# A change to a kernel

A Trainium2 kernel in raw Bass. Each change is traced through the code before it is run; then its result is given, and at the end why.

## The inputs

The reference program's inputs, by name, type and shape:

~~~text
x: float32 [16, 256, 128]
ctx_1024: float32 [16, 64, 128]
fside_BxSxS2_0: float32 [16, 256, 64]
mask_BxS2_ik0: int32 [16, 64]
mask_1x1xSxS2_ik0: int32 [1, 1, 256, 64]
mask_SxS2_bk1: bool [256, 64]
mask_BxS2_bf0: bool [16, 64]
g_xattn: float32 [4]
g_ffn: float32 [4]
L0_xattn_Wq_w: float32 [128, 128]
L0_xattn_Wq_b: float32 [128]
L0_xattn_Wk_w: float32 [128, 128]
L0_xattn_Wk_b: float32 [128]
L0_xattn_Wv_w: float32 [128, 128]
L0_xattn_Wv_b: float32 [128]
L0_xattn_Wo_w: float32 [128, 128]
L0_xattn_Wo_b: float32 [128]
L0_ffn_gate_w: float32 [8, 128]
L0_ffn_W1: float32 [8, 128, 512]
L0_ffn_b1: float32 [8, 512]
L0_ffn_W2: float32 [8, 512, 128]
L0_ffn_b2: float32 [8, 128]
L0_ffn_sW1: float32 [128, 512]
L0_ffn_sb1: float32 [512]
L0_ffn_sW2: float32 [512, 128]
L0_ffn_sb2: float32 [128]
L1_xattn_w_q: float32 [128, 128]
L1_xattn_b_q: float32 [128]
L1_xattn_w_k: float32 [128, 128]
L1_xattn_b_k: float32 [128]
L1_xattn_w_v: float32 [128, 128]
L1_xattn_b_v: float32 [128]
L1_xattn_w_o: float32 [128, 128]
L1_xattn_b_o: float32 [128]
L1_ffn_weight: float32 [128, 128]
L2_xattn_Wq: float32 [128, 128]
L2_xattn_bq: float32 [128]
L2_xattn_Wk: float32 [128, 128]
L2_xattn_bk: float32 [128]
L2_xattn_Wv: float32 [128, 128]
L2_xattn_bv: float32 [128]
L2_xattn_Wo: float32 [128, 128]
L2_xattn_bo: float32 [128]
L2_ffn_w_gate: float32 [128, 16]
L2_ffn_w_noise: float32 [128, 16]
L2_ffn_W1: float32 [16, 128, 256]
L2_ffn_b1: float32 [16, 256]
L2_ffn_W2: float32 [16, 256, 128]
L2_ffn_b2: float32 [16, 128]
L3_xattn_Wq: float32 [128, 128]
L3_xattn_bq: float32 [128]
L3_xattn_Wk: float32 [128, 128]
L3_xattn_bk: float32 [128]
L3_xattn_Wv: float32 [128, 128]
L3_xattn_bv: float32 [128]
L3_xattn_Wo: float32 [128, 128]
L3_xattn_bo: float32 [128]
L3_ffn_switch_w: float32 [128, 8]
L3_ffn_switch_b: float32 [8]
L3_ffn_w1: float32 [8, 128, 512]
L3_ffn_b1: float32 [8, 512]
L3_ffn_w2: float32 [8, 512, 128]
L3_ffn_b2: float32 [8, 128]
~~~

## The kernel

This version passes the check below. Parts that the changes do not touch are left out, as marked.

~~~python
from contextlib import ExitStack
import numpy as np
import concourse.bass as bass
from concourse import mybir
ALU = mybir.AluOpType
ACT = mybir.ActivationFunctionType
AXX = mybir.AxisListType.X
AXXY = mybir.AxisListType.XY
F32 = mybir.dt.float32
I32 = mybir.dt.int32
U32 = mybir.dt.uint32
U8 = mybir.dt.uint8
P = 128
B, S, SK, D = 16, 256, 64, 128
NH, DK = 16, 8
NT = B * S // P
CH = 4
NC = NT // CH
CT = CH * P
QT = S // P
GH = 4
NG = NH // GH
NP = NH // 2
LAYERS = 4
E0, F0 = 8, 512
CHOICES = (2, 1)
HT = NT // 2
HALF = tuple(-(-(c * HT + E0 - 1) // (2 * CH)) * 2 * CH for c in CHOICES)
GROUPS = tuple(2 * tiles // CH for tiles in HALF)
ROWS = max(HALF) * P
E2, F2 = 4, 256
EPS = 1e-5
NEG = -float(2 ** 100)
LAST = 8
class Count:
    def __init__(self, sem, base):
        self.sem, self.base = sem, base
# ... lines 38 to 48 stand in the diff
        self.up, self.act = up, act
# ... lines 50 to 56 stand in the diff
def build(nc, ins, out, sorted_x, sorted_y):
    ctx = ExitStack()
    with ctx:
        def sb(name, shape, dt=F32):
            return ctx.enter_context(nc.sbuf_tensor(name, shape, dt))
        def pb(name, shape=(P, 512)):
            return ctx.enter_context(nc.psum_tensor(name, list(shape), F32))
        def sem(name):
            return ctx.enter_context(nc.semaphore(name))
        x = sb("x", [P, NT, D])
        xnT = sb("xnT", [P, NT * P])
        ctxT = sb("ctxT", [P, (B + 1) * SK])
        ident = sb("ident", [P, P])
        hmask = sb("hmask", [P, GH, SK])
        wat = sb("wat", [P, LAYERS, 4, D])
        bqk = sb("bqk", [P, LAYERS, 2])
        bvh = sb("bvh", [P, LAYERS, D])
        bo = sb("bo", [1, LAYERS, D])
        ones1 = sb("ones1", [1, P])
        tg = sb("tg", [P, 2 * LAYERS])
        bias1 = sb("bias1", [P, B, QT, SK])
        bias2 = sb("bias2", [P, QT, SK])
        bias3 = sb("bias3", [P, B, QT, SK])
        mk1 = sb("mk1", [P, B, SK], I32)
        mk2 = sb("mk2", [P, QT, SK], I32)
        mk3 = sb("mk3", [P, QT, SK], U8)
        kp3 = sb("kp3", [P, B, SK], U8)
        pen3 = sb("pen3", [P, QT, SK])
# ... lines 85 to 88 left out
        gw = sb("gw", [P, 2, E0])
        swb = sb("swb", [P, E0])
        w21 = sb("w21", [P, E2, F2])
        w22 = sb("w22", [P, E2, F2 // P, D])
        b21 = sb("b21", [P, E2, F2 // P])
        b22 = sb("b22", [P, E2, D])
        b2c = sb("b2c", [P, D])
        gc2 = sb("gc2", [P, E2])
        wq4 = sb("wq4", [P, D])
        wab = sb("wab", [P, 4])
        wtn = sb("wtn", [P, 2, D])
        mmean = sb("mmean", [P, P])
        st = sb("st", [P, NT, 6])
        mean = sb("mean", [P, NT])
        vr = sb("vr", [P, 4, NT])
        xn = sb("xn", [P, 2, CH, D])
        xrows = sb("xrows", [P, NT, D])
        czero = sb("czero", [P, 2, 3, SK])
        qTs = sb("qTs", [P, 2, S])
        kblk = sb("kblk", [P, 2, GH, SK])
        vblk = sb("vblk", [P, 2, NP, 4 * DK])
        sbs = sb("sbs", [P, 2, NH * SK])
# ... lines 111 to 117 stand in the diff
        xs = sbs[:, 0, :].rearrange("p (s n) -> p s n", s=2)
        hT = sp[:].rearrange("p j n -> p (j n)").rearrange("p (s f n) -> p s f n", s=2, f=F0 // P)
        wcopy = sp[:].rearrange("p j (w f n) -> p j w f n", w=2, f=F0 // P)
        b1copy = sb("b1copy", [P, CH, F0 // P])
        b2copy = sb("b2copy", [P, 2, CH, D])
        xg = sbs[:, 0, :].rearrange("p (s n) -> p s n", s=2)
        xgT = sbs[:, 1, :].rearrange("p (s n) -> p s n", s=2)
        hs = pT[:, 0].rearrange("p a q -> p (a q)").rearrange("p (s f n) -> p s f n", s=2, f=F0 // P)
        yb = pT[:, 1].rearrange("p a q -> p (a q)").rearrange("p (s n) -> p s n", s=2)
        pen1, pkp = (xrows[:, k * NT // 4:(k + 1) * NT // 4, :].rearrange("p t d -> p (t d)").rearrange("p (b k) -> p b k", b=B) for k in range(2))
        fetched = xrows
        xstage = sb("xstage", [P, 2, CH, D])
        tri = sb("tri", [P, P])
        onesm = sb("onesm", [P, P])
        zeros = sb("zeros", [P, CT])
        pTf = pT[:].rearrange("p s a q -> p (s a q)")
        rt = pTf[:, 0:5 * NT * E0].rearrange("p (k t e) -> p k t e", k=5, t=NT)
        upto = pTf[:, 5 * NT * E0:8 * NT * E0].rearrange("p (k h t e) -> p k h t e", k=2, h=2, e=E0)
        tsum = sb("tsum", [P, 2, 2, E0 // 2 + E0])
        first_row = sb("first_row", [P, NT])
        tile_no = sb("tile_no", [1, max(GROUPS) * CH])
        ended = b2copy[0:1].rearrange("p s t d -> p (s t d)")[:, 0:max(GROUPS) * CH * E0].rearrange("p (n e) -> p n e", e=E0)
# ... lines 140 to 148 left out
        psM = pb("psM")
        psO = pb("psO", (P, 2, 512))
        ld = {n: sem("ld_" + n) for n in "x ctx const attw mask ffn0 ffn1 ffn2 ffn3 gate zero".split()}
# ... lines 152 to 155 left out
        router = dict(zip((1, 7), stages("router", dict(xs=NC, kept=NC), 2)))
        LN = [Stage(**ln[n], **router.get(n, {})) for n in range(2 * LAYERS)]
        att = stages("att", ATT_STEPS, LAYERS)
        added = [{}] + stages("att", KEYS_STEPS, LAYERS - 1)
        AT = [Stage(**att[l], **added[l]) for l in range(LAYERS)]
        FF = [Stage(**stages(f"ffn{n}", dict.fromkeys(names.split(), 0), 1)[0])
# ... lines 162 to 179 left out
        block = ctx.enter_context(nc.Block())
        def x_done(n):
            l, ffn = divmod(n, 2)
            if not ffn:
                return AT[l].x(NT)
            return FF[l].x({0: 2 * NC, 1: NC, 2: NC * (E2 + 1), 3: NC}[l])
        def tile_of(b, qt):
            return b * QT + qt
# ... lines 188 to 211 left out
        def _(sp_):
            sp_.dma_start(x[:], ins["x"].rearrange("(t p) d -> p t d", p=P)).then_inc(ld["x"], 16)
            sp_.dma_start(ctxT[:, 0:B * SK], ins["ctxT"]).then_inc(ld["ctx"], 16)
            sp_.dma_start(ident[:], ins["ident"]).then_inc(ld["const"], 16)
            sp_.dma_start(hmask[:], ins["hmask"]).then_inc(ld["const"], 16)
            sp_.dma_start(iota8[:], ins["iota8"].partition_broadcast(P)).then_inc(ld["const"], 16)
            for l in range(LAYERS):
                sp_.dma_start(wat[:, l], ins["wat"][l].rearrange("w i o -> i w o")).then_inc(ld["attw"], 16)
            sp_.dma_start(bqk[:], ins["bqk"]).then_inc(ld["attw"], 16)
            sp_.wait_ge(s_setup, 2)
            for h in range(2):
                sp_.dma_start(bvh[64 * h:64 * h + 64, :, h * D // 2:(h + 1) * D // 2],
                              ins["bv"][:, h].partition_broadcast(P // 2)).then_inc(ld["attw"], 16)
            sp_.dma_start(bo[:], ins["bo"].partition_broadcast(1)).then_inc(ld["attw"], 16)
# ... lines 226 to 269 left out
        def ln_vector(dve, n):
            q = LN[n]
            if n == 0:
                dve.wait_ge(ld["x"], 16)
                with dve.Fori(0, NC) as c:
                    statistics(0, c * CH, CH)
            else:
                s, v = x_done(n - 1)
                dve.wait_ge(s, v)
            dve.wait_ge(s_stat, (n + 1) * NT)
            even, odd = st[:, :, 0:3], st[:, :, 3:6]
            v, y, a, b_ = (vr[:, k] for k in range(4))
            done = [RN_STEPS * n]
            def step(op):
                done[0] += 1
                op.then_inc(s_rn, 1)
                dve.wait_ge(s_rn, done[0])
            step(nc.vector.tensor_tensor(b_, even[:, :, 1], odd[:, :, 1], ALU.subtract))
            step(nc.vector.tensor_tensor(b_, b_, b_, ALU.mult))
            step(nc.vector.tensor_tensor(v, even[:, :, 2], odd[:, :, 2], ALU.add))
            step(nc.vector.scalar_tensor_tensor(v, b_, D / 4.0, v, ALU.mult, ALU.add))
            step(nc.vector.tensor_scalar(v, v, 1.0 / D, EPS, ALU.mult, ALU.add))
            step(nc.vector.tensor_tensor(mean[:], even[:, :, 1], odd[:, :, 1], ALU.add))
            step(nc.vector.tensor_scalar(mean[:], mean[:], 0.5, None, ALU.mult))
            dve.wait_ge(*q.std(1))
            step(nc.vector.reciprocal(y, a))
            step(nc.vector.tensor_tensor(b_, y, y, ALU.mult))
            step(nc.vector.tensor_tensor(b_, b_, v, ALU.mult))
            step(nc.vector.tensor_scalar(b_, b_, -0.5, 1.5, ALU.mult, ALU.add))
            step(nc.vector.tensor_tensor(y, y, b_, ALU.mult))
            step(nc.vector.scalar_tensor_tensor(a, mean[:], -1.0, y, ALU.mult, ALU.mult))
            def chunk(c, s, first):
                if not first:
                    dve.wait_ge(*q.xt(c - 1))
                    if n in (1, 7):
                        dve.wait_ge(*q.kept(c - 1))
                for t in range(CH - 1):
                    op = nc.vector.tensor_scalar(xn[:, s, t, :], x[:, bass.ds(c * CH + t, 1), :], mean[:, bass.ds(c * CH + t, 1)],
                                                 y[:, bass.ds(c * CH + t, 1)], ALU.subtract, ALU.mult)
                op.then_inc(q.xn.sem, 1)
            for s in range(2):
                chunk(s, s, True)
            with dve.Fori(1, NC // 2) as i:
                for s in range(2):
                    chunk(i * 2 + s, s, False)
        def ln_scalar(act, n, router, after_first=None):
            q = LN[n]
            act.wait_ge(s_rn, RN_STEPS * n + 5)
            nc.scalar.activation(vr[:, 2], vr[:, 0], ACT.Sqrt).then_inc(q.std.sem, 1)
            def normalise(c, s, first):
                if not first:
                    act.wait_ge(*q.xt(c - 1))
                    if router is not None:
                        act.wait_ge(*q.kept(c - 1))
                tile = c * CH + CH - 1
                nc.scalar.activation(xn[:, s, CH - 1, :], x[:, bass.ds(tile, 1), :].rearrange("p a d -> p (a d)"), ACT.Identity,
                                     bias=vr[:, 2, bass.ds(tile, 1)], scale=vr[:, 1, bass.ds(tile, 1)]).then_inc(q.xa.sem, 1)
            def evac(c, s, first):
                act.wait_ge(*q.xt(c + 1))
                ps = psO[:, s, :]
                nc.scalar.activation(xnT[:, bass.ds(c * CT, CT)], ps, ACT.Copy).then_inc(q.xnT.sem, 1)
                if router is not None:
                    if not first:
                        act.wait_ge(s_lg[router], c - 1)
                    nc.scalar.activation(xs[:, s, :], ps, ACT.Copy).then_inc(q.xs.sem, 1)
# ... lines 335 to 348 left out
        def ln_tensor(pe, n, router, after_first=None, before_last=None):
            q = LN[n]
            def logits(c, s):
                pe.wait_ge(*q.xs(c + 1))
                for t in range(CH):
                    mm = nc.tensor.matmul(psM[:, bass.ds((c * CH + t) * E0, E0)], xs[:, s, t * P:(t + 1) * P],
                                          gw[:, router, :], start=True, stop=True)
                mm.then_inc(s_lg[router], 1)
            def chunk(c, s, first):
                pe.wait_ge(*q.xn(c + 1))
                pe.wait_ge(*q.xa(c + 1))
                if not first:
                    pe.wait_ge(*(q.xnT if router is None else q.xs)(c - 1))
                ps = psO[:, s, :]
                for t in range(CH):
                    mm = nc.tensor.transpose(ps[:, t * P:(t + 1) * P], xn[:, s, t, :], ident[:])
                mm.then_inc(q.xt.sem, 1)
# ... lines 366 to 378 left out
        def units(eng, unit, tail):
            for k in range(2 * QT):
                unit(k, k // QT, k // QT, k % QT, k)
            with eng.Fori(1, B // 2 - 1) as i:
                for j in range(2 * QT):
                    unit(i * (2 * QT) + j, i * 2 + j // QT, j // QT, j % QT, None)
            for k in range(NT - 2 * QT, NT + tail):
                unit(k, k // QT, k // QT % 2, k % QT, k)
        def known(k, low, high=NT + 2):
            return k is None or low <= k < high
        def att_tensor(pe, l):
            q = AT[l]
            sdone = q.sub if l == 0 else q.added
            def queries(b):
                nc.tensor.matmul(psM[:, 0:S], wat[:, l, 0, :], xnT[:, bass.ds(b * S, S)], start=True, stop=True).then_inc(q.qp.sem, 1)
            def keys_values(b, s):
                pe.wait_ge(*q.ctx(b + 1))
                nc.tensor.matmul(psM[:, S:S + SK], wat[:, l, 1, :], czero[:, s, 1, :], start=True, stop=True)
                for h in range(2):
                    at = S + SK + h * D // 2
                    mm = nc.tensor.matmul(psM[:, at:at + D // 2], czero[:, s, 1 - h:3 - h, :].rearrange("p a k -> p (a k)"),
                                          wat[:, l, 2, h * D // 2:(h + 1) * D // 2], start=True, stop=True)
                mm.then_inc(q.kv.sem, 1)
            def scores(b, s, first):
                pe.wait_ge(*q.qT(b + 1))
                pe.wait_ge(*q.kblk(b + 1))
                if not first:
                    pe.wait_ge(*sdone(2 * b))
                for g in range(NG):
                    r = slice(32 * g, 32 * g + 32)
                    for qt in range(QT):
                        mm = nc.tensor.matmul(psS[:, g, qt * 256:qt * 256 + 256], qTs[r, s, qt * P:(qt + 1) * P],
                                              kblk[r, s, :, :].rearrange("p h k -> p (h k)"), start=True, stop=True)
                mm.then_inc(q.scores.sem, 1)
            def transpose_rows(u, j, h, first):
                if not first:
                    pe.wait_ge(*q.pT(2 * u + h))
                for i in range(4):
                    p = 4 * h + i
                    mm = nc.tensor.transpose(psT[:, i * P:(i + 1) * P], sp[:, j, p * P:(p + 1) * P], ident[:])
                mm.then_inc(q.t.sem, 1)
            def times_values(u, s, qt, h):
                pe.wait_ge(*q.pT(2 * u + h + 1))
                for g in (2 * h, 2 * h + 1):
                    for pp in range(2):
                        a = 2 * g + pp
                        mm = nc.tensor.matmul(psO[32 * g:32 * g + 32, qt, 0:P], vblk[:, s, a, :], pT[:, qt, a, :],
                                              start=(pp == 0), stop=(pp == 1), tile_position=(0, 32 * g))
                if h:
                    mm.then_inc(q.o.sem, 1)
            def unit(u, b, s, qt, k):
                j = 2 * s + qt
                last_s = s if qt else 1 - s
                if known(k, 0, NT):
                    pe.wait_ge(*q.prob(u + 1))
                    transpose_rows(u, j, 0, k == 0)
# ... lines 435 to 440 stand in the diff
                    if known(k, 3):
                        pe.wait_ge(*q.x(u - 2))
                    pe.wait_ge(*q.vblk(b + qt))
                    times_values(u - 1, last_s, 1 - qt, 0)
                if known(k, 0, NT):
                    transpose_rows(u, j, 1, False)
                if known(k, 1, NT + 1):
                    times_values(u - 1, last_s, 1 - qt, 1)
                if known(k, 2):
                    pe.wait_ge(*q.attnT(u - 1))
                    nc.tensor.matmul(psO[:, qt, 256:256 + D], attnT[:, qt, :], wat[:, l, 3, :], start=True, stop=False)
                    nc.tensor.matmul(psO[:, qt, 256:256 + D], ones1[:, :], bo[:, l, :], start=False, stop=True).then_inc(q.y.sem, 1)
                if qt == 0 and known(k, 0, NT - 2 * QT):
                    scores(b + 2, s, False)
# ... lines 455 to 460 stand in the diff
            pe.wait_ge(s_vz, 1)
            if l == 0:
                pe.wait_ge(ld["attw"], 8 * 16)
            if l == 1:
# ... lines 465 to 470 stand in the diff
            scores(1, 1, False)
            units(pe, unit, 2)
        def att_scalar(act, l):
            q = AT[l]
# ... lines 475 to 483 stand in the diff
            def exp_rows(u, j):
                act.wait_ge(*q.sub(u + 1))
                nc.scalar.activation(sp[:, j, :], sp[:, j, :], ACT.Exp).then_inc(q.esc.sem, 1)
            def evac_rows(u, qt, h):
                act.wait_ge(*q.t(2 * u + h + 1))
                nc.scalar.activation(pT[:, qt, 4 * h:4 * h + 4, :].rearrange("p a q -> p (a q)"), psT[:, :], ACT.Copy).then_inc(q.pT.sem, 1)
            def unit(u, b, s, qt, k):
                if known(k, 2):
# ... lines 492 to 499 stand in the diff
            if l == 0:
                act.wait_ge(ld["attw"], 8 * 16)
            def first_queries():
# ... lines 503 to 509 stand in the diff
            exp_rows(2, 2)
# ... lines 511 to 516 stand in the diff
                dve.wait_ge(*q.scores(b + 1))
                if l == 0:
                    nc.vector.tensor_reduce(mx[:, j, :], src.rearrange("p g (h k) -> p k g h", h=GH), AXXY, ALU.max).then_inc(q.mx.sem, 1)
                    dve.wait_ge(*q.mx(u + 1))
                    if not early:
                        dve.wait_ge(*q.t(2 * u - 6))
                    nc.vector.tensor_tensor(sp[:, j, :].rearrange("p (g h k) -> p g h k", g=NG, h=GH),
                                            src.rearrange("p g (h k) -> p g h k", h=GH),
                                            mx[:, j, :].rearrange("p (a c k) -> p a c k", a=1, c=1).broadcast_to([P, NG, GH, SK]),
                                            ALU.subtract).then_inc(q.sub.sem, 1)
                else:
                    if not first:
                        dve.wait_ge(*q.sub(u - 1))
                    bias = bias2[:, qt, :] if l == 2 else (bias1 if l == 1 else bias3)[:, bass.ds(b, 1), qt, :]
                    bias = bias.rearrange("p k -> p () () k") if l == 2 else bias.rearrange("p b k -> p b () k")
                    nc.vector.tensor_tensor(sbs[:, qt, :].rearrange("p (g h k) -> p g h k", g=NG, h=GH),
                                            src.rearrange("p g (h k) -> p g h k", h=GH),
                                            bias.broadcast_to([P, NG, GH, SK]), ALU.add).then_inc(q.added.sem, 1)
                    dve.wait_ge(*q.added(u + 1))
                    nc.vector.tensor_reduce(mx[:, j, 0:NH], sbs[:, qt, :].rearrange("p (h k) -> p h k", k=SK), AXX, ALU.max).then_inc(q.mx.sem, 1)
            def sum_rows(u, j, early):
                dve.wait_ge(*q.esc(u + 1))
                if not early:
                    dve.wait_ge(*q.prob(u - 1))
                n = SK if l == 0 else NH
                rd = rden[:, j % 2, 0:n]
                rows = sp[:, j, :].rearrange("p (h k) -> p k h" if l == 0 else "p (h k) -> p h k", k=SK)
                nc.vector.tensor_reduce(rd, rows, AXX, ALU.add).then_inc(q.esum.sem, 1)
                dve.wait_ge(*q.esum(u + 1))
                nc.vector.reciprocal(rd, rd).then_inc(q.erec.sem, 1)
            def output(u, qt):
                dve.wait_ge(*q.o(u + 1))
                nc.vector.tensor_copy(attnT[:, qt, :], psO[:, qt, 0:P]).then_inc(q.attnT.sem, 1)
            def residual(u, qt):
                dve.wait_ge(*q.y(u + 1))
                xt = x[:, bass.ds(u, 1), :].rearrange("p a d -> p (a d)")
# ... lines 553 to 558 stand in the diff
                    output(u - 1, 1 - qt)
                if known(k, 2):
                    residual(u - 2, qt)
                if known(k, 0, NT - 2):
                    sum_rows(u + 2, (j + 2) % 4, not known(k, 0))
# ... lines 564 to 569 stand in the diff
                dve.wait_ge(s_pen, 8)
            for v in range(3):
                score_rows(v, v // QT, v, v < 2, True)
                if v:
                    sum_rows(v - 1, v - 1, True)
            units(dve, unit, 2)
        def att_gpsimd(pool, l):
            q = AT[l]
            def context(b, s, early):
# ... lines 579 to 590 stand in the diff
                    pool.wait_ge(*q.o(2 * b - 2))
                for pp in range(2):
                    op = nc.gpsimd.tensor_tensor(
                        vblk[:, s, :, :].rearrange("k (g e) c -> k g e c", e=2)[:, :, pp, 2 * DK * pp:2 * DK * (pp + 1)].rearrange("k g (h d) -> k g h d", h=2),
                        vraw[:, s, :].rearrange("k (h g e d) -> k g h e d", h=2, g=NG, e=2)[:, :, :, pp, :],
                        bvh[:, l, :].rearrange("k (h g e d) -> k g h e d", h=2, g=NG, e=2)[:, :, :, pp, :], ALU.add)
                op.then_inc(q.vblk.sem, 1)
            def shift(u, j, early):
                qt = j % 2
                pool.wait_ge(*q.mx(u + 1))
                if not early:
                    pool.wait_ge(*q.t(2 * u - 6))
                nc.gpsimd.tensor_tensor(sp[:, j, :].rearrange("p (h k) -> p h k", k=SK), sbs[:, qt, :].rearrange("p (h k) -> p h k", k=SK),
                                        mx[:, j, 0:NH].rearrange("p (h k) -> p h k", k=1).broadcast_to([P, NH, SK]),
                                        ALU.subtract).then_inc(q.sub.sem, 1)
            def scale(u, j):
                buf = sp[:, j, :].rearrange("p (h k) -> p h k", k=SK)
                if l == 0:
                    rd = rden[:, j % 2, :].rearrange("p (a k) -> p a k", a=1)
                else:
                    rd = rden[:, j % 2, 0:NH].rearrange("p (h k) -> p h k", k=1)
                pool.wait_ge(*q.erec(u + 1))
# ... lines 613 to 620 stand in the diff
                    if known(k, 0, NT - 2 * QT):
                        context(b + 3, 1 - s, False)
                    if known(k, 0, NT - QT):
                        values(b + 1, 1 - s, not known(k, 2))
                if known(k, 0, NT - 2):
# ... lines 626 to 633 stand in the diff
                if l:
                    shift(v, v, True)
                if v:
                    scale(v - 1, v - 1)
            units(pool, unit, 0)
        def route_vector(dve, r):
            done = [0]
            def step(op):
                done[0] += 1
                op.then_inc(s_rt[r], 1)
                dve.wait_ge(s_rt[r], done[0])
            lg = psM[:, 0:NT * E0].rearrange("p (t e) -> p t e", e=E0)
            pr, oh1, oh2, tmp, cnt = (rt[:, k] for k in range(5))
            m, sm, m1, m2, idx = (rs[:, k] for k in range(5))
            choices = [oh1, oh2][:CHOICES[r]]
            def over(v):
                return v.rearrange("p (t e) -> p t e", e=1).broadcast_to([P, NT, E0])
            iota = iota8[:, :].rearrange("p (t e) -> p t e", t=1).broadcast_to([P, NT, E0])
            def one_hot(dst, src, top):
                step(nc.vector.tensor_reduce(top, src, AXX, ALU.max))
                step(nc.vector.tensor_tensor(tmp, src, over(top), ALU.is_equal))
                step(nc.vector.tensor_tensor(cnt, tmp, iota, ALU.mult))
# ... lines 656 to 660 left out
            else:
                step(nc.vector.tensor_tensor(pr, lg, swb[:, :].rearrange("p (t e) -> p t e", t=1).broadcast_to([P, NT, E0]), ALU.add))
# ... lines 663 to 665 left out
            step(nc.vector.tensor_reduce(sm, pr, AXX, ALU.add))
            step(nc.vector.reciprocal(sm, sm))
            step(nc.vector.tensor_tensor(pr, pr, over(sm), ALU.mult))
            one_hot(oh1, pr, m1)
            if r == 0:
                step(nc.vector.tensor_tensor(tmp, pr, oh1, ALU.mult))
# ... lines 672 to 674 left out
                step(nc.vector.tensor_tensor(cnt, oh1, oh2, ALU.add))
# ... lines 676 to 685 left out
            for d in (1, 2, 4, 8):
                step(nc.vector.tensor_tensor(upto[:, 1 - src, :, h:], upto[:, src, :, h:], upto[:, src, :, h - d:h + HT - d], ALU.add))
# ... lines 688 to 690 left out
            step(nc.vector.tensor_tensor(many, total.rearrange("p h e -> p h e ()").broadcast_to([P, 2, E0, HT]),
                                         first_row[:, 0:HT].rearrange("p (a c k) -> p a c k", a=1, c=1).broadcast_to([P, 2, E0, HT]), ALU.is_gt))
            step(nc.vector.tensor_reduce(tsum[:, 0, :, g:], many, AXX, ALU.add))
            st_ = 0
            for d in (1, 2, 4):
                step(nc.vector.tensor_tensor(tsum[:, 1 - st_, :, g:], tsum[:, st_, :, g:], tsum[:, st_, :, g - d:g + E0 - d], ALU.add))
                st_ = 1 - st_
            cnt4 = cnt.rearrange("p (h t) e -> p h t e", h=2)
            step(nc.vector.tensor_tensor(cnt4, ps[:, 0], upto[:, src, :, h - 1:h + HT - 1], ALU.add))
            for half in range(2):
                step(nc.vector.scalar_tensor_tensor(cnt4[:, half], tsum[:, st_, half, g - 1:g + E0 - 1].rearrange("p e -> p () e").broadcast_to([P, HT, E0]),
                                                    float(P), cnt4[:, half], ALU.mult, ALU.add))
            for k, oh in enumerate(choices):
                step(nc.vector.tensor_tensor(tmp, cnt, oh, ALU.mult))
                step(nc.vector.tensor_reduce(idx, tmp, AXX, ALU.add))
                step(nc.vector.tensor_copy(rows[:, 0:NT * CHOICES[r]].rearrange("p (t c) -> p t c", c=CHOICES[r])[:, :, k], idx))
            rows_at = done[0]
            step(nc.vector.tensor_scalar(tsum[:, st_, 1, g:], tsum[:, st_, 1, g:], float(HALF[r]), None, ALU.add))
            n = GROUPS[r] * CH
            step(nc.vector.tensor_tensor(ended[:, 0:n, :].rearrange("p (h n) e -> p h n e", h=2),
                                         tile_no[:, 0:n].rearrange("p (h n e) -> p h n e", h=2, e=1).broadcast_to([1, 2, n // 2, E0]),
                                         tsum[0:1, st_, :, g:].rearrange("p h e -> p h () e").broadcast_to([1, 2, n // 2, E0]), ALU.is_ge))
            step(nc.vector.tensor_reduce(expf[:, 0:n], ended[:, 0:n, :], AXX, ALU.add))
# ... lines 714 to 716 left out
            if r == 0:
                step(nc.vector.tensor_tensor(sm, m1, m2, ALU.add))
                step(nc.vector.reciprocal(sm, sm))
                step(nc.vector.tensor_scalar(sm, sm, tgc, None, ALU.mult))
                step(nc.vector.tensor_tensor(pw[:, 0], m1, sm, ALU.mult))
                step(nc.vector.tensor_tensor(pw[:, 1], m2, sm, ALU.mult))
            else:
                step(nc.vector.tensor_scalar(pw[:, 0], m1, tgc, None, ALU.mult))
# ... lines 725 to 735 left out
        def shared_tensor(pe):
            q, nf = FF[0], F0 // P
            pe.wait_ge(*LN[1].xnT(NC))
            pe.wait_ge(ld["ffn0"], (2 * (E0 + 1) + 1) * 16)
            def up(c, first):
                for f in range(nf):
                    if not first:
                        pe.wait_ge(*q.dact((c - 1) * nf + f + 1))
                    nc.tensor.matmul(psS[:, f, :], w1[:, E0, f * P:(f + 1) * P], xnT[:, bass.ds(c * CT, CT)], start=True, stop=True).then_inc(q.dup.sem, 1)
# ... lines 745 to 766 left out
        def shared_scalar(act):
            q, nf = FF[0], F0 // P
            def chunk(c, s, first):
                for f in range(nf):
# ... lines 771 to 773 left out
                    nc.scalar.activation(hT[:, s, f, :], psS[:, f, :], ACT.Gelu, bias=b1[:, 0, E0, f:f + 1]).then_inc(q.dact.sem, 1)
# ... lines 775 to 779 left out
        def shared_vector(dve):
            q = FF[0]
            with dve.Fori(0, NC // 2) as i:
                for s in range(2):
                    c = i * 2 + s
                    dve.wait_ge(*q.dy(c + 1))
                    xt = x[:, bass.ds(c * CH, CH), :].rearrange("p a d -> p (a d)")
                    nc.vector.scalar_tensor_tensor(xt, psO[:, s, :], tg[:, LAYERS:LAYERS + 1], xt, ALU.mult, ALU.add).then_inc(q.x.sem, 1)
# ... lines 788 to 795 left out
        def moe_tensor(pe, r):
# ... lines 797 to 834 left out
            if r:
                pe.wait_ge(*LN[7].xnT(NC))
# ... lines 837 to 841 left out
        def moe_scalar(act, r):
# ... lines 843 to 849 left out
            def gelu(j, t, first):
# ... lines 851 to 853 left out
                for f in range(nf):
                    op = nc.scalar.activation(hs[:, t % 2, f, :], psS[:, t % 2, f * P:(f + 1) * P], func, bias=b1copy[:, t, f:f + 1])
# ... lines 856 to 863 left out
        def moe_vector(dve, r):
# ... lines 865 to 874 left out
            def outputs(g, s, k, first):
# ... lines 876 to 879 left out
                nc.vector.tensor_tensor(yb[:, s, :], psO[:, s, :], b2copy[:, s].rearrange("p t d -> p (t d)"), ALU.add).then_inc(q.ye.sem, 1)
            def group(g, s, k, first, last):
                for t in range(CH):
                    if t == 0:
                        copy_weights(g * CH + 3, s, 3, first and s == 0)
                    elif not last:
# ... lines 886 to 889 left out
            def combine(h, cc):
                c = h * (NC // 2) + cc
                dve.wait_ge(s_ga[r][cc % 2], (h * (NC // 4) + cc // 2 + 1) * nch * CH * 16)
                for n in range(nch):
                    if n:
                        dve.wait_ge(*q.ix(c + 1))
                    for t in range(CH):
                        xt = x[:, bass.ds(c * CH + t, 1), :].rearrange("p a d -> p (a d)")
                        y = fetched[:, (cc * CH + t) * nch + n, :] if nch == 2 else fetched[:, bass.ds(c * CH + t, 1), :].rearrange("p a d -> p (a d)")
                        op = nc.vector.scalar_tensor_tensor(xt, y, pw[:, n, bass.ds(c * CH + t, 1)], xt, ALU.mult, ALU.add)
# ... lines 900 to 914 left out
        def penalties(pool):
            pool.wait_ge(ld["mask"], 5 * 16)
            nc.gpsimd.tensor_scalar(pen1, mk1[:], 0.0, NEG, ALU.is_equal, ALU.mult).then_inc(s_pen, 1)
            nc.gpsimd.tensor_scalar(bias2[:], mk2[:], 0.0, NEG, ALU.is_equal, ALU.mult).then_inc(s_pen, 1)
            nc.gpsimd.tensor_scalar(pen3[:], mk3[:], NEG, None, ALU.mult).then_inc(s_pen, 1)
            nc.gpsimd.tensor_scalar(pkp, kp3[:], NEG, None, ALU.mult).then_inc(s_pen, 1)
            pool.wait_ge(s_pen, 4)
            for qt in range(QT):
                nc.gpsimd.tensor_tensor(bias1[:, :, qt, :], bias1[:, :, qt, :], pen1, ALU.add).then_inc(s_pen, 1)
                nc.gpsimd.tensor_tensor(bias3[:, :, qt, :], pkp, pen3[:, qt, :].rearrange("p (a k) -> p a k", a=1).broadcast_to([P, B, SK]),
                                        ALU.add).then_inc(s_pen, 1)
            pool.wait_ge(s_pen, 8)
        def moe_gpsimd(pool, r):
            q, nch = LN[1 if r == 0 else 7], CHOICES[r]
            nt = CH * nch
            def keep(c, s, first):
                pool.wait_ge(*q.xn(c + 1))
                pool.wait_ge(*q.xa(c + 1))
                nc.gpsimd.tensor_copy(xrows[:, bass.ds(c * CH, CH), :], xn[:, s]).then_inc(q.kept.sem, 1)
# ... lines 934 to 956 left out
            pool.wait_ge(*q.kept(NC))
# ... lines 958 to 978 left out
        def tern_prepare_vector(dve):
            dve.wait_ge(ld["ffn1"], 16)
            nc.vector.tensor_reduce(wab[:, 0:1], wq4[:], AXX, ALU.add, apply_absolute_value=True).then_inc(s_tw, 1)
            dve.wait_ge(s_ws, 1)
            nc.vector.tensor_scalar(wab[:, 1:2], psM[:, 0:1], EPS, None, ALU.max).then_inc(s_tw, 1)
# ... lines 984 to 986 left out
            nc.vector.tensor_scalar(wtn[:, 0], wq4[:], wab[:, 2:3], None, ALU.mult).then_inc(s_tw, 1)
# ... lines 988 to 993 left out
            nc.vector.tensor_scalar(wq4[:], wtn[:, 0], wab[:, 1:2], None, ALU.mult).then_inc(s_tw, 1)
        def tern_tensor(pe):
            q = FF[1]
            pe.wait_ge(*LN[3].xnT(NC))
            pe.wait_ge(s_tw, 8)
            def chunk(c, s, first):
                if not first:
                    pe.wait_ge(*q.act(c - 1))
                nc.tensor.matmul(psS[:, s, :], wq4[:], xnT[:, bass.ds(c * CT, CT)], start=True, stop=True).then_inc(q.up.sem, 1)
# ... lines 1003 to 1025 left out
        def tern_vector(dve):
            q = FF[1]
            with dve.Fori(0, NC // 2) as i:
                for s in range(2):
                    c = i * 2 + s
                    dve.wait_ge(*q.y(c + 1))
                    xt = x[:, bass.ds(c * CH, CH), :].rearrange("p a d -> p (a d)")
                    nc.vector.scalar_tensor_tensor(xt, psO[:, s, :], tg[:, LAYERS + 1:LAYERS + 2], xt, ALU.mult, ALU.add).then_inc(q.x.sem, 1)
                    dve.wait_ge(*q.x(c + 1))
                    statistics(4, c * CH, CH)
        def four_prepare_vector(dve):
# ... lines 1037 to 1039 left out
            nc.vector.tensor_scalar(gc2[:, :], tg[:, LAYERS + 2:LAYERS + 3].broadcast_to([P, E2]), low * top, None, ALU.mult).then_inc(s_setup, 1)
            dve.wait_ge(s_setup, 3)
            nc.vector.tensor_scalar(gc2[:, 1:2], tg[:, LAYERS + 2:LAYERS + 3], top, None, ALU.mult).then_inc(s_setup, 1)
            dve.wait_ge(s_setup, 4)
            nc.vector.tensor_scalar(b2c[:], b22[:, 0, :], gc2[:, 0:1], None, ALU.mult).then_inc(s_setup, 1)
            for e in range(1, E2):
                dve.wait_ge(s_setup, 4 + e)
                nc.vector.scalar_tensor_tensor(b2c[:], b22[:, e, :], gc2[:, e:e + 1], b2c[:], ALU.mult, ALU.add).then_inc(s_setup, 1)
        def four_tensor(pe):
            q, ne, nf = FF[2], E2, F2 // P
            pe.wait_ge(*LN[5].xnT(NC))
            pe.wait_ge(ld["ffn2"], (2 * E2 + 2) * 16)
            def up(c, e, first_chunk):
                for f in range(nf):
# ... lines 1054 to 1056 left out
                    nc.tensor.matmul(psS[:, k % 4, :], w21[:, e, f * P:(f + 1) * P], xnT[:, bass.ds(c * CT, CT)], start=True, stop=True).then_inc(q.up.sem, 1)
# ... lines 1058 to 1075 left out
        def four_scalar(act):
            q, ne, nf = FF[2], E2, F2 // P
            def chunk(c, first):
                for e in range(ne):
                    for f in range(nf):
# ... lines 1081 to 1083 left out
                        nc.scalar.activation(hT[:, e % 2, f, :], psS[:, (e * nf + f) % 4, :], ACT.Relu, bias=b21[:, e, f:f + 1]).then_inc(q.act.sem, 1)
# ... lines 1085 to 1087 left out
        def four_vector(dve):
            q, ne = FF[2], E2
            with dve.Fori(0, NC) as c:
                for e in range(ne):
# ... lines 1092 to 1094 left out
                    xt = x[:, bass.ds(c * CH, CH), :].rearrange("p a d -> p (a d)")
                    nc.vector.scalar_tensor_tensor(xt, psO[:, e % 2, :], gc2[:, e:e + 1], xt, ALU.mult, ALU.add).then_inc(q.x.sem, 1)
                dve.wait_ge(*q.x(c * (ne + 1) + ne))
                xc = x[:, bass.ds(c * CH, CH), :]
                nc.vector.tensor_tensor(xc, xc, b2c[:, :].rearrange("p (a d) -> p a d", a=1).broadcast_to([P, CH, D]), ALU.add).then_inc(q.x.sem, 1)
# ... lines 1100 to 1102 left out
        def _(pe):
            pe.wait_ge(ld["const"], 9 * 16)
            pe.wait_ge(s_setup, 1)
            for n in range(LAST):
                l, ffn = divmod(n, 2)
                if ffn:
                    ln_tensor(pe, n, {1: 0, 7: 1}.get(n))
                else:
                    att_tensor(pe, l)
                    continue
                if l in (0, 3):
                    rank_tensor(pe, l // 3)
                    if l == 0:
                        shared_tensor(pe)
                        pe.wait_ge(s_tw, 1)
                        nc.tensor.matmul(psM[:, 0:1], mmean[:, :], wab[:, 0:1], start=True, stop=True).then_inc(s_ws, 1)
                    moe_tensor(pe, l // 3)
                elif l == 1:
# ... lines 1121 to 1124 left out
        def _(act):
# ... lines 1126 to 1128 left out
            for n in range(LAST):
                l, ffn = divmod(n, 2)
                if ffn:
                    ln_scalar(act, n, {1: 0, 7: 1}.get(n))
                else:
                    att_scalar(act, l)
                    continue
                if l in (0, 3):
                    route_scalar(act, l // 3)
                    if l == 0:
                        shared_scalar(act)
                    moe_scalar(act, l // 3)
                elif l == 1:
                    tern_scalar(act)
                else:
                    four_scalar(act)
        @block.vector
        def _(dve):
            nc.vector.memset(ones1[:], 1.0)
            nc.vector.memset(mmean[:], 1.0 / (D * D)).then_inc(s_setup, 1)
            nc.vector.memset(bvh[:], 0.0)
            nc.vector.memset(czero[:], 0.0)
            nc.vector.memset(zeros[:], 0.0)
            nc.vector.memset(onesm[:], 1.0)
            nc.vector.memset(vblk[:], 0.0).then_inc(s_setup, 1)
            nc.vector.memset(ctxT[:, B * SK:(B + 1) * SK], 0.0).then_inc(s_vz, 1)
            dve.wait_ge(s_tg, 1)
# ... lines 1156 to 1165 stand in the diff
                        tern_prepare_vector(dve)
                        four_prepare_vector(dve)
                    moe_vector(dve, l // 3)
                elif l == 1:
                    tern_vector(dve)
                else:
                    four_vector(dve)
        @block.gpsimd
        def _(pool):
            pool.wait_ge(ld["ctx"], 16)
            pool.wait_ge(ld["const"], 9 * 16)
            pool.wait_ge(ld["attw"], 8 * 16)
            pool.wait_ge(s_vz, 1)
            for n in range(LAST):
                l, ffn = divmod(n, 2)
                if not ffn:
                    att_gpsimd(pool, l)
                elif l in (0, 3):
                    moe_gpsimd(pool, l // 3)
def kernel(**inputs):
    import concourse.bacc as bacc
    from concourse.bass_utils import run_bass_kernel_spmd
# ... lines 1188 to 1194 left out
    head = np.arange(P) // DK % GH
    data = {
        "x": a["x"].reshape(B * S, D),
        "ctxT": T(a["ctx_1024"].reshape(B * SK, D)),
        "ident": np.eye(P, dtype=np.float32),
        "hmask": np.repeat((head[:, None] == np.arange(GH)).astype(np.float32)[:, :, None] / np.float32(np.sqrt(DK)), SK, 2).astype(np.float32),
        "iota8": (np.arange(E0) - E0).astype(np.float32),
        "wat": np.stack([np.stack([by_half(T(a[w.format(n)])) if n == "v" else T(a[w.format(n)]) for n in "qkvo"]) for w, _ in att]),
        "bqk": np.ascontiguousarray(np.stack([np.stack([a[b.format(n)] for n in "qk"]) for _, b in att]).transpose(2, 0, 1)),
# ... lines 1204 to 1220 left out
        "mk2": a["mask_1x1xSxS2_ik0"].reshape(S, SK),
# ... lines 1222 to 1232 left out
    out = nc.dram_tensor("out_dram", (B * S, D), F32, kind="ExternalOutput").ap()
# ... lines 1234 to 1236 left out
    return r.results[0]["out_dram"].reshape(B, S, D)
~~~

## The check

Each version is built for the chip and then run in the instruction-level simulator with its race detector on. The run must end, and the outputs must be finite and agree with the reference within bounds. A version can fail by a data race, a semaphore race, a deadlock, NaN or inf, wrong values, a read of memory that it has not written, or a refusal by the build. The simulator fills memory that was never written with NaN and refuses most reads of bytes that still belong to an earlier tile.

## Change 1, to the kernel above

~~~diff
--- before.py
+++ after.py
@@ -38,11 +38,11 @@
     def __call__(self, value):
         return self.sem, self.base + value
 class Stage:
-    def __init__(self, std=None, xn=None, xt=None, xnT=None, xs=None, kept=None, xa=None, ctx=None, kraw=None, vraw=None, kv=None, qp=None, qT=None, kblk=None, vblk=None, scores=None, mx=None, sub=None,
+    def __init__(self, std=None, xn=None, xt=None, xnT=None, xs=None, kept=None, xa=None, ctx=None, vraw=None, kv=None, qp=None, qT=None, kblk=None, vblk=None, scores=None, mx=None, sub=None,
                  t=None, pT=None, o=None, attnT=None, y=None, x=None, esc=None, esum=None, erec=None, prob=None,
                  added=None, up=None, act=None, dup=None, dact=None, dy=None, copied=None, xgt=None, xgT=None, ye=None, ix=None):
         self.std, self.xn, self.xt, self.xnT, self.xs, self.kept, self.xa = std, xn, xt, xnT, xs, kept, xa
-        self.ctx, self.kraw, self.vraw, self.kv, self.qp, self.qT, self.kblk, self.vblk = ctx, kraw, vraw, kv, qp, qT, kblk, vblk
+        self.ctx, self.vraw, self.kv, self.qp, self.qT, self.kblk, self.vblk = ctx, vraw, kv, qp, qT, kblk, vblk
         self.scores, self.mx, self.sub, self.t, self.pT, self.o = scores, mx, sub, t, pT, o
         self.esc, self.esum, self.erec, self.prob, self.added = esc, esum, erec, prob, added
         self.attnT, self.y, self.x = attnT, y, x
@@ -50,7 +50,7 @@
         self.dup, self.dact, self.dy, self.copied, self.xgt, self.xgT, self.ye, self.ix = dup, dact, dy, copied, xgt, xgT, ye, ix
 RN_STEPS = 13
 LN_STEPS = dict(std=1, xn=NC, xa=NC, xt=NC, xnT=NC)
-ATT_STEPS = dict(ctx=B + 1, kraw=B, vraw=B, kv=B, qp=B, qT=B, kblk=B, vblk=B, scores=B, mx=NT, sub=NT, esc=NT, esum=NT, erec=NT, prob=NT,
+ATT_STEPS = dict(ctx=B + 1, vraw=B, kv=B, qp=B, qT=B, kblk=B, vblk=B, scores=B, mx=NT, sub=NT, esc=NT, esum=NT, erec=NT, prob=NT,
                  t=2 * NT, pT=2 * NT, o=NT, attnT=NT, y=NT, x=NT)
 KEYS_STEPS = dict(added=NT)
 FFN_NAMES = "up act y x dup dact dy copied xgt xgT ye ix"
@@ -111,7 +111,6 @@
         sp = sb("sp", [P, 4, NH * SK])
         pT = sb("pT", [P, 2, NP, P])
         mx = sb("mx", [P, 4, SK])
-        kraw = sb("kraw", [P, 2, SK])
         vraw = sb("vraw", [P, 2, D])
         rden = sb("rden", [P, 2, SK])
         attnT = sb("attnT", [P, 2, P])
@@ -435,6 +434,7 @@
                 if qt == 0 and known(k, 0, NT - 2 * QT):
                     pe.wait_ge(*q.vraw(b + 2))
                     pe.wait_ge(*q.qT(b + 2))
+                    pe.wait_ge(*q.kblk(b + 2))
                     keys_values(b + 2, s)
                     queries(b + 2)
                 if known(k, 1, NT + 1):
@@ -455,6 +455,7 @@
             def first_queries():
                 pe.wait_ge(*LN[2 * l].xnT(1))
                 pe.wait_ge(*q.vraw(2))
+                pe.wait_ge(*q.kblk(2))
                 queries(0)
                 pe.wait_ge(*q.qT(1))
                 queries(1)
@@ -465,6 +466,7 @@
                 pe.wait_ge(s_tw, 2)
             keys_values(0, 0)
             pe.wait_ge(*q.vraw(1))
+            pe.wait_ge(*q.kblk(1))
             keys_values(1, 1)
             ln_tensor(pe, 2 * l, None, first_queries, lambda: scores(0, 0, True))
             pe.wait_ge(*LN[2 * l].xnT(NC))
@@ -475,9 +477,8 @@
             def evac_queries(b, s):
                 act.wait_ge(*q.qp(b + 1))
                 nc.scalar.activation(qTs[:, s, :], psM[:, 0:S], ACT.Identity, bias=bqk[:, l, 0:1]).then_inc(q.qT.sem, 1)
-            def evac_keys_values(b, s, first):
-                act.wait_ge(*q.kv(b + 1))
-                nc.scalar.activation(kraw[:, s, :], psM[:, S:S + SK], ACT.Identity, bias=bqk[:, l, 1:2]).then_inc(q.kraw.sem, 1)
+            def evac_values(b, s, first):
+                act.wait_ge(*q.kblk(b + 1))
                 if not first:
                     act.wait_ge(*q.vblk(b - 1))
                 nc.scalar.activation(vraw[:, s, :], psM[:, S + SK:S + SK + D], ACT.Copy).then_inc(q.vraw.sem, 1)
@@ -492,8 +493,9 @@
                     act.wait_ge(*q.o(u - 1))
                 evac_rows(u, qt, 0)
                 if qt == 0 and known(k, 0, NT - 2 * QT):
+                    act.wait_ge(*q.kblk(b + 3))
                     evac_queries(b + 2, s)
-                    evac_keys_values(b + 2, s, False)
+                    evac_values(b + 2, s, False)
                 evac_rows(u, qt, 1)
                 if known(k, 0, NT - 3):
                     exp_rows(u + 3, (2 * s + qt + 3) % 4)
@@ -503,7 +505,7 @@
                 for b in range(2):
                     evac_queries(b, b)
             for b in range(2):
-                evac_keys_values(b, b, True)
+                evac_values(b, b, True)
             ln_scalar(act, 2 * l, None, first_queries)
             exp_rows(0, 0)
             exp_rows(1, 1)
@@ -511,6 +513,9 @@
             units(act, unit, 0)
         def att_vector(dve, l):
             q = AT[l]
+            def keys(b, s):
+                nc.vector.scalar_tensor_tensor(kblk[:, s, :, :], psM[:, S:S + SK].rearrange("p (a k) -> p a k", a=1).broadcast_to([P, GH, SK]),
+                                               bqk[:, l, 1:2], hmask[:, :, :], ALU.add, ALU.mult).then_inc(q.kblk.sem, 1)
             def score_rows(u, b, j, first, early):
                 qt = j % 2
                 src = psS[:, :, qt * 256:(qt + 1) * 256]
@@ -553,6 +558,10 @@
                 nc.vector.scalar_tensor_tensor(xt, psO[:, qt, 256:256 + D], tg[:, l:l + 1], xt, ALU.mult, ALU.add).then_inc(q.x.sem, 1)
             def unit(u, b, s, qt, k):
                 j = 2 * s + qt
+                if qt == 0 and known(k, 0, NT - 2 * QT):
+                    dve.wait_ge(*q.qp(b + 3))
+                    dve.wait_ge(*q.scores(b + 1))
+                    keys(b + 2, s)
                 if known(k, 0, NT - 3):
                     score_rows(u + 3, b + 1 + qt, (j + 3) % 4, False, not known(k, 1))
                 if known(k, 1, NT + 1):
@@ -564,6 +573,12 @@
                 if known(k, 2):
                     dve.wait_ge(*q.x(u - 1))
                     statistics(2 * l + 1, u - 2, 1)
+            if l == 0:
+                dve.wait_ge(ld["attw"], 8 * 16)
+            for b in range(2):
+                dve.wait_ge(*q.kv(b + 1))
+                keys(b, b)
+            ln_vector(dve, 2 * l)
             if l == 0:
                 dve.wait_ge(s_tg, 1)
             if l == 1:
@@ -579,12 +594,6 @@
                 if not early:
                     pool.wait_ge(*q.kv(b - 1))
                 nc.gpsimd.tensor_copy(czero[:, s, 1, :], ctxT[:, bass.ds(b * SK, SK)]).then_inc(q.ctx.sem, 1)
-            def keys(b, s, early):
-                pool.wait_ge(*q.kraw(b + 1))
-                if not early:
-                    pool.wait_ge(*q.scores(b - 1))
-                nc.gpsimd.tensor_tensor(kblk[:, s, :, :], kraw[:, s, :].rearrange("p (a k) -> p a k", a=1).broadcast_to([P, GH, SK]),
-                                        hmask[:, :, :], ALU.mult).then_inc(q.kblk.sem, 1)
             def values(b, s, early):
                 pool.wait_ge(*q.vraw(b + 1))
                 if not early:
@@ -613,8 +622,6 @@
                 nc.gpsimd.tensor_tensor(buf, buf, rd.broadcast_to([P, NH, SK]), ALU.mult).then_inc(q.prob.sem, 1)
             def unit(u, b, s, qt, k):
                 j = 2 * s + qt
-                if qt == 0 and known(k, 0, NT - 2 * QT):
-                    keys(b + 2, s, False)
                 if l and known(k, 0, NT - 3):
                     shift(u + 3, (j + 3) % 4, not known(k, 1))
                 if qt == 1:
@@ -626,8 +633,6 @@
                     scale(u + 2, (j + 2) % 4)
             for b in range(2):
                 context(b, b, True)
-            for b in range(2):
-                keys(b, b, True)
             values(0, 0, True)
             context(2, 0, False)
             for v in range(3):
@@ -1156,10 +1161,12 @@
             dve.wait_ge(ld["const"], 9 * 16)
             for n in range(LAST):
                 l, ffn = divmod(n, 2)
-                ln_vector(dve, n)
-                if not ffn:
+                if ffn:
+                    ln_vector(dve, n)
+                else:
                     att_vector(dve, l)
-                elif l in (0, 3):
+                    continue
+                if l in (0, 3):
                     route_vector(dve, l // 3)
                     if l == 0:
                         shared_vector(dve)
~~~

### Trace

1. The diff, hunk by hunk.
 - `Stage` and `ATT_STEPS`: the `kraw` semaphore is dropped.
 - SBUF: buffer `kraw` is dropped.
 - PE unit: `pe.wait_ge(*q.kblk(b + 2))` is added before `keys_values(b + 2, s)`.
 - PE prologue: waits `kblk(2)` before `queries(0)` and `kblk(1)` before `keys_values(1, 1)`.
 - ACT: `evac_values` no longer evacuates K and waits `kblk(b+1)` in place of `kv(b+1)`; in the unit `kblk(b + 3)` comes before `evac_queries`.
 - DVE: new `keys`, reading psM[:, 256:320], `bqk`, `hmask` and writing `kblk`. It is called at the head of each even unit and twice before `ln_vector`, which moves into `att_vector`.
 - Pool: `keys` and its calls are removed.
 - DVE block: the `continue` form for attention layers.

2. The new operand. `scalar_tensor_tensor(kblk[:, s, :, :], psM..., bqk[:, l, 1:2], hmask, ADD, MULT)` has one PSUM tensor input, one SBUF tensor, one [P,1] SBUF scalar and an fp32 SBUF output. The Trainium skill's PSUM page allows VectorE at most one tensor input from PSUM, and pointer scalars do not count. Both tensor inputs and the output have shape [128, 4, 64], and everything starts at partition 0, so the hang rule about two SBUF inputs in different quadrants does not apply. The value is (K + bias)·hmask, which is what ACT and Pool computed before in two steps. The move of engine also keeps Pool away from PSUM. Legal.

3. Who wrote `hmask` and `bqk` before DVE reads them? `dve.wait_ge(ld["const"], 9 * 16)` precedes the layer loop. `dve.wait_ge(ld["attw"], 8 * 16)` is added at l == 0, and the attw loads are 4 + 1 + 2 + 1 = 8. Two of them follow `sp_.wait_ge(s_setup, 2)`, whose increments come from DVE memsets issued before that wait. No cycle there, and later layers inherit the loads.

4. Prologue, with counts relative to the layer. PE `keys_values(0,0)` waits ctx(1) and raises kv to 1. DVE waits kv(1), reads K, kblk becomes 1. ACT waits kblk(1), reads V, vraw becomes 1. PE waits vraw(1) and kblk(1), then writes b=1, kv=2. DVE waits kv(2), kblk=2; ACT waits kblk(2), vraw=2. PE `first_queries` waits xnT(1), vraw(2), kblk(2) before writing psM[0:256]. DVE and ACT therefore take turns in the psM bank, and PE writes only when both are done. ACT's V read follows kv through DVE's own wait. `queries(1)` waits qT(1), as before.

5. Does DVE, now waiting on kv before `ln_vector(2l)`, block something PE needs for kv? PE's `keys_values(0,0)` stands before `ln_tensor` and needs ctx(1), from `context(0,0,True)`, which has no wait, plus s_vz, attw and, at l == 1, s_tw 2. DVE gives s_vz before the loop and s_tw in `tern_prepare_vector`, issued before `moe_vector` of layer 0. ACT's `evac_values` stands before `ln_scalar`. PE reaches the layer once its previous FFN work is issued, which waits on DVE work of that FFN, already earlier on DVE's queue. None of these printed lines needs LN 2l. `ln_vector` then follows `keys(1,1)` with its x_done and s_stat waits unchanged, so the prologue does not lock.

6. First steady trip, u=0, b=0, s=0. PE waits prob(1), transposes half 0, then waits vraw(2), qT(2), kblk(2), all met by the prologue once ACT evacuates the second query. It writes K, V, then Q for b=2: kv=3, qp=3. DVE waits qp(3) and scores(1), then `keys(2, 0)` makes kblk=3. ACT, after `evac_rows(0, 0, 0)`, waits kblk(3), evacuates Q (qp(3)) and then V. Does qp(3) cover the K columns, written by an earlier matmul with a different semaphore? The TensorE page says matmuls start and complete in program order, so qp, on the later matmul, covers kv.

7. Bank exclusion in the steady state. DVE's psM read ends at kblk(b+3). ACT's first psM read waits that count. PE's next psM write, for b+3, needs vraw(b+3), qT(b+3), kblk(b+3), so both readers have finished. Even DVE against ACT, which the PSUM page counts as a collision, is closed by `act.wait_ge(*q.kblk(b + 3))`.

8. Reuse of `kblk[:, s]`. `keys(b+2, s)` overwrites the slot read by `scores(b)`; `dve.wait_ge(*q.scores(b + 1))` means b+1 completed score groups, so scores(b) is finished. For the next layer, kv(1) comes from a matmul later in PE order than the last scores. The reader is ordered too: `scores(b+2)` waits kblk(b+3).

9. Can DVE at the head of unit u=2b wait in a circle? Middle trip u=8, b=4: DVE needs qp(7). PE gets there after prob(9), from Pool `scale(8)` in unit 6, fed by DVE `sum_rows(8)` in unit 6. Before that, PE unit 7 needs x(5), from DVE `residual(4)` in unit 6, and attnT(6), from `output(5)` in unit 6. PE's transpose in unit 8 needs pT(16), from ACT `evac_rows(7, 1, 1)` in unit 7, ahead of ACT's new wait. PE therefore needs DVE through unit 6 only, besides kblk(6), from unit 6, and vraw(6) and qT(6), from ACT unit 6.

10. DVE must also finish unit 7: `output(6)` needs o(7) and `residual(5)` needs y(6), both issued in PE unit 7. `score_rows(10)` needs scores(6), from PE unit 6, and `sum_rows(9)` needs esc(10), from ACT unit 6. These close. ACT before its kblk(7) wait needs t(17), which PE posts before `queries(6)`, and `exp_rows(10)` from unit 7, fed by DVE or Pool unit 7. After qp(7) PE's x(6) comes from `residual(5)`, DVE unit 7; its pT(17) from ACT `evac_rows(8, 0, 0)`, before the new wait. `scores(6)` at the unit's end needs sub(12) or added(12), produced by `score_rows(11)` right after `keys` in DVE unit 8. No circle.

11. Last trips: `known(k, 0, 28)` holds for even k up to 26, so b=13 asks qp(16), kblk(16), vraw(16), equal to B=16. The Fori covers b=2..13 with k None; the units from k=28 skip all four engines' calls alike.

12. What Pool lost with its `keys`. `values(0,0)` still waits vraw(1); `context(b)` waits kv(b-1); `values(b)` waits o(2b-2); `shift` waits mx and t(2u-6). Writes into `vblk` at a new layer follow vraw(1), which follows kblk(1), kv(1) and so earlier PE reads. `vraw[:, s]` reuse keeps `vblk(b - 1)`. Nothing leaned on kraw or scores alone. The sole `kblk` incrementer is now DVE.

13. Weighing: every buffer, bank and count traced closes. The riskiest new access is DVE's read of psM beside ACT's query read; `act.wait_ge(*q.kblk(b + 3))` closes it. Left-out lines (`ln_tensor`'s end, `penalties`' call site) are not altered. The forecast is a pass.

Verdict before the run: it passes the check (chance of passing: 90 in 100).

### Result

The version passed the check.

## Why change 1 passed

A near version failed with a data race:

~~~text
PsumBankConflict: PSUM bank conflict (core 0): Activation READ(psM) and the earlier DVE READ(psM) both use PSUM bank 5, partitions 0-31, and nothing orders them: the earlier instruction is DVE instruction #9 and engine Activation is only synchronized with DVE instructions through #8.
[cut]
~~~

From that version to this one:

~~~diff
--- before.py
+++ after.py
@@ -478,6 +478,6 @@
                 act.wait_ge(*q.qp(b + 1))
                 nc.scalar.activation(qTs[:, s, :], psM[:, 0:S], ACT.Identity, bias=bqk[:, l, 0:1]).then_inc(q.qT.sem, 1)
-            def evac_keys_values(b, s, first):
-                act.wait_ge(*q.kv(b + 1))
+            def evac_values(b, s, first):
+                act.wait_ge(*q.kblk(b + 1))
                 if not first:
                     act.wait_ge(*q.vblk(b - 1))
@@ -494,6 +494,7 @@
                 evac_rows(u, qt, 0)
                 if qt == 0 and known(k, 0, NT - 2 * QT):
+                    act.wait_ge(*q.kblk(b + 3))
                     evac_queries(b + 2, s)
-                    evac_keys_values(b + 2, s, False)
+                    evac_values(b + 2, s, False)
                 evac_rows(u, qt, 1)
                 if known(k, 0, NT - 3):
@@ -505,5 +506,5 @@
                     evac_queries(b, b)
             for b in range(2):
-                evac_keys_values(b, b, True)
+                evac_values(b, b, True)
             ln_scalar(act, 2 * l, None, first_queries)
             exp_rows(0, 0)
~~~

The change most easily breaks in bank psM. K, V and Q of a batch all lie there, and DVE now reads the K columns that ACT used to read itself. DVE's `keys` starts after kv (or qp), and so could ACT's reads of Q and V: both engines would then read one bank together. The Trainium skill's PSUM page counts two reads by different engines in one bank and quadrant as a collision, even at disjoint columns.

Two ACT waits keep them apart. `evac_values` opens with `act.wait_ge(*q.kblk(b + 1))`, and the unit has `act.wait_ge(*q.kblk(b + 3))` before `evac_queries(b + 2, s)`. `kblk` is raised by `keys` itself, so each ACT read follows the DVE read. PE writes the next batch only after vraw, qT and kblk.

The near version waits `act.wait_ge(*q.kv(b + 1))` instead and lacks the unit's wait. Its message names an ACT read of psM and an earlier DVE read, both in bank 5, with ACT synchronized one DVE instruction short (#8, not #9). The DVE instruction is likely the first `keys`, and the ACT read likely the value evacuation in the prologue; the message does not print their lines. Whether the unit's wait alone would be missed was not run.

The trace in hindsight. The forecast was right. Steps 4, 6 and 7 decided it: they name the shared bank, read against read included, and quote the wait that the near version lacks. Step 4 covers the prologue, where the near version likely failed.

Step 12 is false in "The sole `kblk` incrementer is now DVE" only if Pool kept one; the diff removes Pool's `keys`, so it holds. Three details of other steps are false, and none changes the verdict. Step 3 says that two of the attw loads follow `sp_.wait_ge(s_setup, 2)`; three do, the two of `bvh` and the one of `bo`. Step 9 says that PE needs DVE through unit 6 only; `keys_values(6, 0)` also waits ctx(7), which Pool raises in unit 7, in layers after the first behind `shift(10)`, and that needs mx(11) from DVE unit 7. Unit 7 still stands before the new DVE wait, so there is no circle. Step 11 has b=13 ask vraw(16); PE asks vraw(15) there, and vraw(16) is what `evac_values(15, 1, False)` raises.

Step 13 set aside the left-out end of `ln_tensor` and the call site of `penalties`. The result settles the doubts about deadlock and operand legality in the simulator and the build; the pass proves nothing for a chip.

To carry over. When a PSUM read moves to another engine, check that every other engine's later access to that bank and quadrant, reads included, is ordered after the moved read, as here by a wait on its own completion count, in the prologue as well as in the loop.
